# A change to a kernel

A Trainium2 kernel in raw Bass. Each change is traced through the code before it is run; then its result is given, and at the end why.

## The inputs

From the reference program:

~~~python
kernel_name = 'mk_adaln_d2_jaxref_r8_39e927'
~~~

The reference program's inputs, by name, type and shape:

~~~text
L0_attn_x: float32 [32, 256, 128]
L0_attn_Wqkv: float32 [1536, 128]
L0_attn_Wo: float32 [128, 512]
L0_ffn_wqkv: float32 [2, 128, 1536]
L0_ffn_q_scale: float32 [2, 64]
L0_ffn_k_scale: float32 [2, 64]
L0_ffn_wo: float32 [2, 512, 128]
L0_ffn_ln_g: float32 [2, 128]
L0_ffn_ln_b: float32 [2, 128]
L0_ffn_w1: float32 [2, 128, 682]
L0_ffn_b1: float32 [2, 682]
L0_ffn_w2: float32 [2, 341, 128]
L0_ffn_b2: float32 [2, 128]
L0_c: float32 [32, 128]
L0_wmod: float32 [128, 768]
L1_attn_W_q: float32 [128, 128]
L1_attn_W_k: float32 [128, 128]
L1_attn_W_v: float32 [128, 128]
L1_attn_W_o: float32 [128, 128]
L1_ffn_w_gate: float32 [352, 128]
L1_ffn_w_up: float32 [352, 128]
L1_ffn_w_down: float32 [128, 352]
L1_c: float32 [32, 128]
L1_wmod: float32 [128, 768]
~~~

## The kernel

This version passes the check below. Parts that the changes do not touch are left out, as marked.

~~~python
from contextlib import ExitStack
import concourse.bass as bass
from concourse import mybir
ALU = mybir.AluOpType
ACT = mybir.ActivationFunctionType
AX_X = mybir.AxisListType.X
F32 = mybir.dt.float32
BF16 = mybir.dt.bfloat16
U32 = mybir.dt.uint32
P = 128
T = 256
NT = T // P
LANES = 2
HEADS, DH = 8, 64
INNER = HEADS * DH
CHEADS, CDH = 16, 8
CHUNKS = INNER // P
DEPTH = 2
HID = 341
HID_ROWS = [128, 128, HID - 256]
FF = 352
FF_ROWS = [128, 128, FF - 256]
BLOCK = 16
WINDOW = 64
N_LN = 6
N_HEADS = 3 * HEADS + CHEADS
N_MOD = 6
QSTEPS = 15
SS_SCALE = 2.0 ** 17
def bank_uses():
    uses = [("x", 0)]
    def norm(k):
        uses.extend([(f"mean{k}", 2), (f"var{k}", 3)])
    def core(first, heads, group):
        for h in range(heads + 2):
            if h < heads:
                uses.append((f"S{first + h}", (first + h) % 2))
            if 1 <= h <= heads:
                uses.append((f"P{first + h - 1}", 2))
            if h >= 2 and (h - 2) % group == 0:
                uses.append((f"O{first + h - 2}", 3))
    norm(0)
    uses += [("A.q0", 0), ("A.q1", 1), ("A.k0", 2), ("A.k1", 3), ("A.v0", 0), ("A.v1", 1)]
    core(0, HEADS, 2)
    uses += [("A.oT0", 0), ("A.oT1", 1), ("A.out", 2)]
    norm(1)
    for l in range(DEPTH):
        uses += [(f"B{l}.{n}", b) for n, b in (("q0", 0), ("q1", 1), ("k0", 2), ("k1", 3), ("v0", 0), ("v1", 1),
                                               ("qT0", 2), ("qT1", 3), ("kT0", 0), ("kT1", 1))]
        core(HEADS * (1 + l), HEADS, 2)
        uses += [(f"B{l}.oT0", 0), (f"B{l}.oT1", 1), (f"B{l}.out", 2)]
        norm(2 + l)
        uses += [(f"B{l}.g01", 0), (f"B{l}.g2", 1), (f"B{l}.a01", 2), (f"B{l}.a2", 3), (f"B{l}.y", 0)]
    norm(4)
    uses += [("C.q", 0), ("C.k", 1), ("C.v", 2)]
    core(3 * HEADS, CHEADS, CHEADS)
    uses += [("C.oT", 0), ("C.out", 1)]
    norm(5)
    uses += [("D.h", 0), ("D.xT", 1), ("D.g0", 2), ("D.g1", 3), ("D.u0", 0), ("D.u1", 1),
             ("D.hT0", 2), ("D.hT1", 3), ("D.out", 0), ("out", 1)]
    return uses
def count_uses(uses):
    total, place = [0] * 4, {}
    for name, b in uses:
        assert name not in place
        place[name] = (b, total[b])
        total[b] += 1
    return place, total
def adaln_program(nc, a, out, n_batch):
    ctx = ExitStack()
    with ctx:
        build(nc, ctx, a, out, n_batch)
def build(nc, ctx, a, out, n_batch):
    def sb(name, shape, dt=F32):
        return ctx.enter_context(nc.sbuf_tensor(name, shape, dt))
    def per_lane(name, shape, dt=F32):
        return [sb(f"{name}_{L}", shape, dt) for L in range(LANES)]
    def sem(name):
        return ctx.enter_context(nc.semaphore(name))
    def lane_sem(name):
        return [sem(f"{name}_{L}") for L in range(LANES)]
# ... lines 82 to 110 left out
    eps_col = sb("eps_col", [P, 1])
    ss_bias = sb("ss_bias", [P, 1])
    x_in = per_lane("x_in", [P, NT, P])
    x_out = per_lane("x_out", [P, NT, P])
# ... lines 115 to 118 left out
    centred = per_lane("centred", [P, T])
    square = per_lane("square", [P, T])
    rstd = per_lane("rstd", [P, T])
# ... lines 122 to 126 left out
    negmax = per_lane("negmax", [P, 2, NT])
    probs = per_lane("probs", [P, 2, 2 * T])
    probsT = per_lane("probsT", [P, 2, 2 * T])
    rz = per_lane("rz", [P, 2 * CHEADS])
    o = per_lane("o", [P, NT, INNER])
    oT = per_lane("oT", [P, CHUNKS, T])
    qk_cos = per_lane("qk_cos", [P, 4, INNER])
    qk_sin = per_lane("qk_sin", [P, 2, INNER])
    qk_ss = per_lane("qk_ss", [P, 4, HEADS])
    k_heads = per_lane("k_heads", [P, CHEADS, T])
    q_c = per_lane("q_c", [P, 2, T])
    k_c = per_lane("k_c", [P, 2, T])
    ff_h = per_lane("ff_h", [P, NT * FF])
    ff_s = per_lane("ff_s", [P, 2, NT * FF // BLOCK])
    def beside_heads(first, n):
        return [k_heads[L][:].rearrange("p a n -> p (a n)")[:, first:first + n] for L in range(LANES)]
    def thirds(views):
        return [t.rearrange("p (c t) -> p c t", c=3) for t in views]
    gelu = thirds(beside_heads(0, 3 * T))
# ... lines 146 to 149 left out
    bank = [[ctx.enter_context(nc.psum_tensor(f"bank{L}_{b}", [P, 512], F32)) for b in range(4)]
# ... lines 151 to 157 left out
    x_stored = lane_sem("x_stored")
    out_ready = lane_sem("out_ready")
    mod_ready = lane_sem("mod_ready")
    filled = [[sem(f"filled{b}_{L}") for b in range(4)] for L in range(LANES)]
    taken = [[sem(f"taken{b}_{L}") for b in range(4)] for L in range(LANES)]
    s_centred = lane_sem("s_centred")
    s_square = lane_sem("s_square")
    s_logvar = lane_sem("s_logvar")
    s_rstd = lane_sem("s_rstd")
    s_normed = lane_sem("s_normed")
    s_h = lane_sem("s_h")
    s_x = lane_sem("s_x")
    s_y = lane_sem("s_y")
    s_shift = lane_sem("s_shift")
    s_max = lane_sem("s_max")
    s_rz = lane_sem("s_rz")
    s_o = lane_sem("s_o")
    s_qksq = lane_sem("s_qksq")
    s_qkcs = lane_sem("s_qkcs")
    s_ss = lane_sem("s_ss")
    s_ssclamp = lane_sem("s_ssclamp")
    s_logss = lane_sem("s_logss")
    s_rnorm = lane_sem("s_rnorm")
    s_rotsum = lane_sem("s_rotsum")
    s_rot = lane_sem("s_rot")
    s_gelu = lane_sem("s_gelu")
    s_hid = lane_sem("s_hid")
    s_ropec = lane_sem("s_ropec")
    s_qkc = lane_sem("s_qkc")
    s_kheads = lane_sem("s_kheads")
    s_silu = lane_sem("s_silu")
    s_ffh = lane_sem("s_ffh")
    s_q4 = lane_sem("s_q4")
    def is_filled(L, i, name):
        b, n = place[name]
        return filled[L][b], i * per_batch[b] + n + 1
    def is_taken(L, i, name):
        b, n = place[name]
        return taken[L][b], i * per_batch[b] + n + 1
    def is_free(L, i, name):
        b, n = place[name]
        return taken[L][b], i * per_batch[b] + n
    def ps(L, name):
        return bank[L][place[name][0]]
    def sem_filled(L, name):
        return filled[L][place[name][0]]
    def sem_taken(L, name):
        return taken[L][place[name][0]]
    CORES = [("A", 0, HEADS), ("B0", HEADS, HEADS), ("B1", 2 * HEADS, HEADS), ("C", 3 * HEADS, CHEADS)]
    N_MAX = 2 * 3 * HEADS + CHEADS
    N_NORMS = 3 * HEADS // 2 + 1
    def maxima(g):
        return 2 * min(g + 1, 3 * HEADS) + max(0, g + 1 - 3 * HEADS)
    def fp4(dve, src, dst, L, step_sem, base, n, rows=P):
        v = nc.vector
        nb = n // BLOCK
        def blocks(t):
            return t.rearrange("p (b e) -> p b e", e=BLOCK)
        xn, ab, hi, lo = (t[L][0:rows, 0:n] for t in (ff_n, ff_a, ff_c, ff_d))
        scale, inv = ff_s[L][0:rows, 0, 0:nb], ff_s[L][0:rows, 1, 0:nb]
        def over_block(s):
            return s.unsqueeze(2).broadcast_to([rows, nb, BLOCK])
        v.tensor_reduce(inv, blocks(src), AX_X, ALU.max, apply_absolute_value=True).then_inc(step_sem, 1)
        dve.wait_ge(step_sem, base + 1)
        v.tensor_scalar(scale, inv, 1.0 / 6.0, 1e-12, ALU.mult, ALU.max).then_inc(step_sem, 1)
        dve.wait_ge(step_sem, base + 2)
        v.reciprocal(inv, scale).then_inc(step_sem, 1)
        dve.wait_ge(step_sem, base + 3)
        v.tensor_tensor(blocks(xn), blocks(src), over_block(inv), ALU.mult).then_inc(step_sem, 1)
        dve.wait_ge(step_sem, base + 4)
        v.tensor_scalar(ab.bitcast(U32), xn.bitcast(U32), 0x7FFFFFFF, None, ALU.bitwise_and).then_inc(step_sem, 1)
        dve.wait_ge(step_sem, base + 5)
        v.tensor_scalar(hi, ab, 5.0, 2.0, ALU.is_gt, ALU.mult).then_inc(step_sem, 1)
        v.tensor_scalar(lo, ab, 1.75, None, ALU.is_gt).then_inc(step_sem, 1)
        dve.wait_ge(step_sem, base + 6)
# ... lines 233 to 289 left out
    ALL_LOADED = 16 * n_loads
    block = ctx.enter_context(nc.Block())
    @block.sync
    def _(sp):
        sp.wait_ge(ready_pool, 1)
        for dst, src in setup_loads():
            sp.dma_start(dst, src).then_inc(loaded, 16)
        for L in range(LANES):
            sp.dma_start(x_in[L][:], a["x"][L].rearrange("(t p) e -> p t e", p=P)).then_inc(x_loaded[L], 16)
        with sp.Fori(0, loops - 1) as i:
            for L in range(LANES):
                sp.wait_ge(*is_filled(L, i, "x"))
                sp.dma_start(x_in[L][:], a["x"][bass.ds(LANES * i + LANES + L, 1)].rearrange(
                    "o (t p) e -> p (o t) e", p=P)).then_inc(x_loaded[L], 16)
            for L in range(LANES):
                sp.wait_ge(*is_taken(L, i, "out"))
                sp.dma_start(out[bass.ds(LANES * i + L, 1)].rearrange("o (t p) e -> p (o t) e", p=P),
                             x_out[L][:]).then_inc(x_stored[L], 16)
        for L in range(LANES):
            sp.wait_ge(*is_taken(L, loops - 1, "out"))
            sp.dma_start(out[n_batch - LANES + L].rearrange("(t p) e -> p t e", p=P),
                         x_out[L][:]).then_inc(x_stored[L], 16)
        for L in range(LANES):
            sp.wait_ge(x_stored[L], 16 * loops)
    @block.gpsimd
    def _(pool):
        g = nc.gpsimd
        for l in range(2):
            g.memset(w_nat[l][:, 0:3 * P], 0.0)
        for L in range(LANES):
            last = g.memset(shifted[L][:, 0:1], 0.0)
        last.then_inc(ready_pool, 1)
        pool.wait_ge(ready_dve, SETUP_DVE)
        def rope_b(L, i, l):
            for u in range(4):
                pool.wait_ge(s_qkcs[L], i * 4 * DEPTH + 4 * l + u + 1)
                g.tensor_tensor(qk_cos[L][:, u, :], qk_cos[L][:, u, :], qk_sin[L][:, u % 2, :],
                                ALU.add).then_inc(s_rotsum[L], 1)
            pool.wait_ge(s_rnorm[L], i * DEPTH + l + 1)
            for u in range(4):
                pool.wait_ge(s_rotsum[L], i * 4 * DEPTH + 4 * l + u + 1)
                r = qk_cos[L][:, u, :].rearrange("p (h d) -> p h d", d=DH)
                g.tensor_tensor(r, r, qk_ss[L][:, u, :].unsqueeze(2).broadcast_to([P, HEADS, DH]),
                                ALU.mult).then_inc(s_rot[L], 1)
        def rope_c_heads(L, i):
            pool.wait_ge(s_ropec[L], 2 * i + 1)
            g.tensor_tensor(q_c[L][:, 0, :], q_c[L][:, 0, :], q_c[L][:, 1, :], ALU.add).then_inc(s_qkc[L], 1)
            pool.wait_ge(s_ropec[L], 2 * i + 2)
            g.tensor_tensor(k_c[L][:, 0, :], k_c[L][:, 0, :], k_c[L][:, 1, :], ALU.add).then_inc(s_qkc[L], 1)
            pool.wait_ge(s_qkc[L], 2 * i + 2)
            for h in range(CHEADS):
                g.tensor_scalar(k_heads[L][:, h, :], k_c[L][:, 0, :], head_rows[:, h:h + 1], 1.0,
                                ALU.mult, ALU.mult).then_inc(s_kheads[L], 1)
        with pool.Fori(0, loops) as i:
            for L in range(LANES):
                pool.wait_ge(s_x[L], 5 * i)
                g.tensor_copy(mod[L][:], mod_t[:, bass.ds(LANES * i + L, 1), :].rearrange(
                    "p o m -> p (o m)")).then_inc(mod_ready[L], 1)
            for l in range(DEPTH):
                for L in range(LANES):
                    rope_b(L, i, l)
            for L in range(LANES):
                rope_c_heads(L, i)
    @block.tensor
    def _(pe):
# ... lines 355 to 371 left out
        def norm(L, i, k, src):
            pe.wait_ge(*is_free(L, i, f"mean{k}"))
            mm(ps(L, f"mean{k}")[:, 0:T], mean_w[:], src, start=True, stop=True).then_inc(sem_filled(L, f"mean{k}"), 1)
            pe.wait_ge(s_square[L], i * N_LN + k + 1)
            pe.wait_ge(*is_free(L, i, f"var{k}"))
            mm(ps(L, f"var{k}")[:, 0:T], mean_w[:], square[L][:], start=True, stop=True).then_inc(
                sem_filled(L, f"var{k}"), 1)
        def scores(L, i, core, first, h):
# ... lines 380 to 394 left out
        def blocks_of(core):
            return [(0, 0), (0, 1), (1, 0), (1, 1)] if core == "C" else [(0, 0), (1, 0), (1, 1)]
        def turn_probs(L, i, core, g):
            pe.wait_ge(*is_taken(L, i, f"S{g}"))
            pe.wait_ge(*is_free(L, i, f"P{g}"))
            for n in range(len(blocks_of(core))):
                last = tp(ps(L, f"P{g}")[:, n * P:(n + 1) * P], probs[L][:, g % 2, n * P:(n + 1) * P], ident[:])
            last.then_inc(sem_filled(L, f"P{g}"), 1)
# ... lines 403 to 419 left out
        def attention(i, core, first, heads):
            for h in range(heads + 2):
                for L in range(LANES):
                    if h < heads:
                        scores(L, i, core, first, h)
                    if 1 <= h <= heads:
                        turn_probs(L, i, core, first + h - 1)
                    if h >= 2:
                        weighted_values(L, i, core, first, h - 2)
# ... lines 429 to 442 left out
        def tokens_by_features(L, i, name, src, w):
            t = int(name[-1])
            pe.wait_ge(*is_free(L, i, name))
            mm(ps(L, name)[:, 0:w.shape[-1]], src[:, t * P:(t + 1) * P], w, start=True, stop=True).then_inc(
                sem_filled(L, name), 1)
        with pe.Fori(0, loops) as i:
# ... lines 449 to 476 left out
            for l in range(DEPTH):
# ... lines 478 to 484 left out
                for L in range(LANES):
                    for u, name in enumerate(("qT0", "qT1", "kT0", "kT1")):
                        pe.wait_ge(s_rot[L], i * 4 * DEPTH + 4 * l + u + 1)
                        pe.wait_ge(*is_free(L, i, f"{tag}.{name}"))
                        for c in range(CHUNKS):
# ... lines 490 to 492 left out
                for L in range(LANES):
                    for name in ("qT0", "qT1", "kT0", "kT1"):
                        pe.wait_ge(*is_taken(L, i, f"{tag}.{name}"))
                attention(i, tag, first, HEADS)
                for L in range(LANES):
# ... lines 498 to 501 left out
                for L in range(LANES):
                    pe.wait_ge(s_h[L], N_LN * i + 3 + l)
                    for name, cols, at in (("g01", HID, (0, 1)), ("g2", HID, (2,)), ("a01", 0, (0, 1)), ("a2", 0, (2,))):
                        pe.wait_ge(*is_free(L, i, f"{tag}.{name}"))
# ... lines 506 to 510 left out
                for L in range(LANES):
                    pe.wait_ge(*is_free(L, i, f"{tag}.y"))
                    for c, rows in enumerate(HID_ROWS):
                        pe.wait_ge(s_hid[L], i * 3 * DEPTH + 3 * l + c + 1)
                        last = mm(ps(L, f"{tag}.y")[:, 0:T], w2[0:rows, l, c, :], hid[L][0:rows, c, :],
                                  start=(c == 0), stop=(c == 2))
                    last.then_inc(sem_filled(L, f"{tag}.y"), 1)
            for L in range(LANES):
                pe.wait_ge(s_x[L], 5 * i + 3)
                norm(L, i, 4, xT[L][:])
            for L in range(LANES):
                pe.wait_ge(s_h[L], N_LN * i + 5)
                for name, n in (("C.q", 0), ("C.k", 2)):
                    pe.wait_ge(*is_free(L, i, name))
                    for r in range(2):
                        last = mm(ps(L, name)[:, r * T:(r + 1) * T], w_c[:, n + r, :], hT[L][:], start=True, stop=True)
                    last.then_inc(sem_filled(L, name), 1)
                pe.wait_ge(*is_free(L, i, "C.v"))
                for t in range(NT):
                    last = mm(ps(L, "C.v")[:, t * P:(t + 1) * P], hT[L][:, t * P:(t + 1) * P], w_c[:, 4, :],
                              start=True, stop=True)
                last.then_inc(sem_filled(L, "C.v"), 1)
            for L in range(LANES):
                pe.wait_ge(s_qkc[L], 2 * i + 1)
                pe.wait_ge(*is_taken(L, i, "C.v"))
            attention(i, "C", 3 * HEADS, CHEADS)
            for L in range(LANES):
                pe.wait_ge(s_o[L], N_NORMS * (i + 1))
                pe.wait_ge(*is_free(L, i, "C.oT"))
                for t in range(NT):
                    last = tp(ps(L, "C.oT")[:, t * P:(t + 1) * P], o[L][:, t, 0:P], ident[:])
                last.then_inc(sem_filled(L, "C.oT"), 1)
                pe.wait_ge(*is_taken(L, i, "C.oT"))
                pe.wait_ge(*is_free(L, i, "C.out"))
                mm(ps(L, "C.out")[:, 0:T], w_c[:, 5, :], oT[L][:, 0, :], start=True, stop=True).then_inc(
                    sem_filled(L, "C.out"), 1)
            for L in range(LANES):
                pe.wait_ge(s_x[L], 5 * i + 4)
                norm(L, i, 5, xT[L][:])
            for L in range(LANES):
                pe.wait_ge(s_h[L], N_LN * i + 6)
                pe.wait_ge(*is_free(L, i, "D.h"))
                for t in range(NT):
                    last = tp(ps(L, "D.h")[:, t * P:(t + 1) * P], hT[L][:, t * P:(t + 1) * P], ident[:])
                last.then_inc(sem_filled(L, "D.h"), 1)
            for L in range(LANES):
# ... lines 557 to 560 left out
                last.then_inc(sem_filled(L, "D.xT"), 1)
                pe.wait_ge(*is_taken(L, i, "D.xT"))
                for w, what in ((wg_q, "g"), (wu_q, "u")):
                    for t in range(NT):
                        tokens_by_features(L, i, f"D.{what}{t}", oT[L][:, 0, :], w[:])
            for L in range(LANES):
# ... lines 567 to 574 left out
                for t in range(NT):
                    pe.wait_ge(*is_taken(L, i, f"D.hT{t}"))
                for c, rows in enumerate(FF_ROWS):
                    last = mm(ps(L, "D.out")[:, 0:T], wd_q[0:rows, c, :], hT_q[L][0:rows, c, :],
# ... lines 579 to 584 left out
                    last = tp(ps(L, "out")[:, t * P:(t + 1) * P], xT[L][:, t * P:(t + 1) * P], ident[:])
                last.then_inc(sem_filled(L, "out"), 1)
    @block.scalar
    def _(act):
        f = nc.scalar.activation
        act.wait_ge(loaded, ALL_LOADED)
        f(c_t[:], c_t[:], ACT.Silu).then_inc(ready_act, 1)
        f(wqkv_a[:, 0:INNER], wqkv_a[:, 0:INNER], ACT.Copy, scale=DH ** -0.5).then_inc(ready_act, 1)
        act.wait_ge(ready_dve, SETUP_DVE)
        def norm(L, i, k, gain, bias, dst):
            act.wait_ge(s_centred[L], i * N_LN + k + 1)
            f(square[L][:], centred[L][:], ACT.Square).then_inc(s_square[L], 1)
            act.wait_ge(*is_filled(L, i, f"var{k}"))
            f(rstd[L][:], ps(L, f"var{k}")[:, 0:T], ACT.Ln, bias=eps_col[:]).then_inc(sem_taken(L, f"var{k}"), 1)
            act.wait_ge(*is_taken(L, i, f"var{k}"))
            f(rstd[L][:], rstd[L][:], ACT.Exp, scale=-0.5).then_inc(s_rstd[L], 1)
            act.wait_ge(s_normed[L], i * N_LN + k + 1)
            f(dst, centred[L][:], ACT.Identity, bias=bias, scale=gain).then_inc(s_h[L], 1)
        def exps(L, i, core, g):
            name = f"S{g}"
            act.wait_ge(s_max[L], i * N_MAX + maxima(g))
            wide = (T, 2 * T) if core == "C" else (P, 3 * P)
            at = 0
            for t in range(NT):
                last = f(probs[L][:, g % 2, at:wide[t]], ps(L, name)[:, at:wide[t]], ACT.Exp,
                         bias=negmax[L][:, g % 2, t:t + 1])
                at = wide[t]
            last.then_inc(sem_taken(L, name), 1)
        def probs_turned(L, i, core, g):
            n = 2 * T if core == "C" else 3 * P
            act.wait_ge(*is_filled(L, i, f"P{g}"))
            f(probsT[L][:, g % 2, 0:n], ps(L, f"P{g}")[:, 0:n], ACT.Copy).then_inc(sem_taken(L, f"P{g}"), 1)
        def attention(i, core, first, heads):
            for h in range(heads + 1):
                for L in range(LANES):
                    if h < heads:
                        exps(L, i, core, first + h)
                    if h >= 1:
                        probs_turned(L, i, core, first + h - 1)
        def values(L, i, tag):
            for t in range(NT):
                act.wait_ge(*is_filled(L, i, f"{tag}.v{t}"))
                f(v_ab[L][:, t, :, 0:DH], ps(L, f"{tag}.v{t}")[:].rearrange("p (h d) -> p h d", d=DH),
                  ACT.Copy).then_inc(sem_taken(L, f"{tag}.v{t}"), 1)
        def out_turned(L, i, tag):
            for t in range(NT):
                act.wait_ge(*is_filled(L, i, f"{tag}.oT{t}"))
                f(oT[L][:, :, t * P:(t + 1) * P], ps(L, f"{tag}.oT{t}")[:].rearrange("p (c n) -> p c n", c=CHUNKS),
                  ACT.Copy).then_inc(sem_taken(L, f"{tag}.oT{t}"), 1)
        def mod_col(L, n):
            return mod[L][:, n:n + 1]
        with act.Fori(0, loops) as i:
            for L in range(LANES):
                act.wait_ge(mod_ready[L], i + 1)
                norm(L, i, 0, mod_col(L, 1), mod_col(L, 0), hT[L][:])
            for L in range(LANES):
                values(L, i, "A")
            attention(i, "A", 0, HEADS)
            for L in range(LANES):
                out_turned(L, i, "A")
            for L in range(LANES):
                norm(L, i, 1, mod_col(L, 4), mod_col(L, 3), yT[L][:])
            for l in range(DEPTH):
                tag, first = CORES[1 + l][0:2]
                for L in range(LANES):
                    for u, name in enumerate(("q0", "q1", "k0", "k1")):
                        n = i * 4 * DEPTH + 4 * l + u
                        act.wait_ge(*is_filled(L, i, f"{tag}.{name}"))
                        if u >= 2:
                            act.wait_ge(s_ss[L], n - 1)
                        f(qk_sq[L][:, u % 2, :], ps(L, f"{tag}.{name}")[:], ACT.Square).then_inc(s_qksq[L], 1)
                    values(L, i, tag)
                for L in range(LANES):
                    act.wait_ge(s_ssclamp[L], i * DEPTH + l + 1)
                    f(qk_ss[L][:], qk_ss[L][:], ACT.Ln, scale=SS_SCALE).then_inc(s_logss[L], 1)
                    act.wait_ge(s_logss[L], i * DEPTH + l + 1)
                    f(qk_ss[L][:], qk_ss[L][:], ACT.Exp, scale=-0.5, bias=ss_bias[:]).then_inc(s_rnorm[L], 1)
                for L in range(LANES):
                    for dst, what in ((qT[L], "qT"), (kT[L], "kT")):
                        for t in range(NT):
                            name = f"{tag}.{what}{t}"
                            act.wait_ge(*is_filled(L, i, name))
                            f(dst[:, :, t * P:(t + 1) * P], ps(L, name)[:].rearrange("p (c n) -> p c n", c=CHUNKS),
                              ACT.Copy).then_inc(sem_taken(L, name), 1)
                attention(i, tag, first, HEADS)
                for L in range(LANES):
                    out_turned(L, i, tag)
                for L in range(LANES):
                    norm(L, i, 2 + l, ln_g[:, l:l + 1], ln_b[:, l:l + 1], hT[L][:])
                for L in range(LANES):
                    for name, at in (("g01", (0, 1)), ("g2", (2,))):
                        act.wait_ge(*is_filled(L, i, f"{tag}.{name}"))
                        for n, c in enumerate(at):
                            rows = HID_ROWS[c]
                            last = f(gelu[L][0:rows, c, :], ps(L, f"{tag}.{name}")[0:rows, n * T:(n + 1) * T], ACT.Gelu,
                                     bias=b1g[0:rows, l, c:c + 1])
                        last.then_inc(sem_taken(L, f"{tag}.{name}"), 1)
            for L in range(LANES):
                norm(L, i, 4, mod_col(L, N_MOD + 1), mod_col(L, N_MOD), hT[L][:])
            for L in range(LANES):
                act.wait_ge(*is_filled(L, i, "C.v"))
                f(v_c[L][:, :, :, 0:CDH], ps(L, "C.v")[:, 0:T].rearrange("p (t h d) -> p t h d", t=NT, d=CDH),
                  ACT.Copy).then_inc(sem_taken(L, "C.v"), 1)
            attention(i, "C", 3 * HEADS, CHEADS)
            for L in range(LANES):
                act.wait_ge(*is_filled(L, i, "C.oT"))
                f(oT[L][:, 0, :], ps(L, "C.oT")[:, 0:T], ACT.Copy).then_inc(sem_taken(L, "C.oT"), 1)
            for L in range(LANES):
                norm(L, i, 5, mod_col(L, N_MOD + 4), mod_col(L, N_MOD + 3), hT[L][:])
            for L in range(LANES):
                act.wait_ge(*is_filled(L, i, "D.xT"))
                f(oT[L][:, 0, :], ps(L, "D.xT")[:, 0:T], ACT.Copy).then_inc(sem_taken(L, "D.xT"), 1)
            for L in range(LANES):
                for t in range(NT):
                    act.wait_ge(*is_filled(L, i, f"D.g{t}"))
                    f(ff_a[L][:, t * FF:(t + 1) * FF], ps(L, f"D.g{t}")[:, 0:FF], ACT.Silu).then_inc(
                        sem_taken(L, f"D.g{t}"), 1)
            for L in range(LANES):
                for t in range(NT):
                    act.wait_ge(*is_filled(L, i, f"D.hT{t}"))
                    for c, rows in enumerate(FF_ROWS):
                        last = f(hT_q[L][0:rows, c, t * P:(t + 1) * P], ps(L, f"D.hT{t}")[0:rows, c * P:(c + 1) * P],
                                 ACT.Copy)
                    last.then_inc(sem_taken(L, f"D.hT{t}"), 1)
            for L in range(LANES):
                if True:
                    act.wait_ge(*is_filled(L, i, "out"))
                    act.wait_ge(x_stored[L], 16 * i)
                    f(x_out[L][:], ps(L, "out")[:, 0:T].rearrange("p (t e) -> p t e", t=NT), ACT.Copy).then_inc(
                        sem_taken(L, "out"), 1)
    @block.vector
    def _(dve):
        v = nc.vector
        done = 0
        v.memset(mean_w[:], 1.0 / P)
        v.memset(eps_col[:], 1e-5)
        v.memset(ss_bias[:], 0.5 * float(__import__("math").log(SS_SCALE)))
        for L in range(LANES):
            v.memset(v_ab[L][:, :, :, DH:DH + 1], 1.0)
            v.memset(v_c[L][:, :, :, CDH:CDH + 1], 1.0)
        dve.wait_ge(loaded, ALL_LOADED)
        for l in range(DEPTH):
            for t in range(NT):
                v.tensor_tensor(xpos[:, l, t], xpos[:, l, t], head_scale[:, l], ALU.mult)
        dve.wait_ge(ready_pe, 1)
        for l in range(2):
# ... lines 731 to 741 left out
        dve.wait_ge(ready_dve, 2)
        v.scalar_tensor_tensor(size, size, -1.0, size, ALU.mult, ALU.max).then_inc(ready_dve, 1)
        dve.wait_ge(ready_dve, 3)
        v.tensor_scalar(size, size, 0.25, None, ALU.max).then_inc(ready_dve, 1)
        dve.wait_ge(ready_dve, 4)
        v.scalar_tensor_tensor(sign, sign, -1.0, size, ALU.add, ALU.mult).then_inc(ready_dve, 1)
        dve.wait_ge(ready_dve, 5)
        v.tensor_copy(gates[:, :, :, 2], sign).then_inc(ready_dve, 1)
        for n, (w, cols, L) in enumerate(((w_nat[0], 3 * P, 0), (w_nat[1], 3 * P, 0), (ff_h[1], FF, 0))):
# ... lines 751 to 755 left out
        v.tensor_copy(wu_q[:], bank[0][3][:, 0:FF])
        for c, rows in enumerate(FF_ROWS):
            last = v.tensor_copy(wd_q[0:rows, c, :], bank[1][0][0:rows, c * P:(c + 1) * P])
        last.then_inc(ready_dve, 1)
        def norm(L, i, k, src):
            dve.wait_ge(*is_filled(L, i, f"mean{k}"))
            v.tensor_tensor(centred[L][:], src, ps(L, f"mean{k}")[:, 0:T], ALU.subtract).then_inc(
                s_centred[L], 1)
            v.engine_nop().then_inc(sem_taken(L, f"mean{k}"), 1)
            dve.wait_ge(s_rstd[L], i * N_LN + k + 1)
            v.tensor_tensor(centred[L][:], centred[L][:], rstd[L][:], ALU.mult).then_inc(s_normed[L], 1)
        def row_max(L, i, core, g):
            name = f"S{g}"
            dve.wait_ge(*is_filled(L, i, name))
            if core == "C":
                v.tensor_reduce(negmax[L][:, g % 2, :], ps(L, name)[:].rearrange("p (t n) -> p t n", t=NT), AX_X,
                                ALU.max, negate=True).then_inc(s_max[L], 1)
            else:
                v.tensor_reduce(negmax[L][:, g % 2, 0:1], ps(L, name)[:, 0:P], AX_X, ALU.max,
                                negate=True).then_inc(s_max[L], 1)
                v.tensor_reduce(negmax[L][:, g % 2, 1:2], ps(L, name)[:, P:3 * P], AX_X, ALU.max,
                                negate=True).then_inc(s_max[L], 1)
        def normalise(L, i, core, first, h, n_norm):
            group, w = (CHEADS, CDH + 1) if core == "C" else (2, DH + 1)
            name = f"O{first + h - group + 1}"
            dve.wait_ge(*is_filled(L, i, name))
            acc = ps(L, name)[:, 0:group * NT * w].rearrange("p (h t w) -> p h t w", t=NT, w=w)
            recip = rz[L][:, 0:group * NT].rearrange("p (h t) -> p h t", t=NT)
# ... lines 784 to 790 left out
            last.then_inc(s_o[L], 1)
            v.engine_nop().then_inc(sem_taken(L, name), 1)
        def attention(i, core, first, heads, n_norm):
            group = CHEADS if core == "C" else 2
            for h in range(heads + 2):
                for L in range(LANES):
                    if h < heads:
                        row_max(L, i, core, first + h)
                    if h >= 2 and (h - 2) % group == group - 1:
                        normalise(L, i, core, first, h - 2, n_norm + (h - 2) // group)
        def shift(L, i, n_y, n):
            dve.wait_ge(s_y[L] if n_y else s_h[L], 4 * i + n_y if n_y else i * N_LN + 2)
            v.tensor_copy(shifted[L][0:P // 2, 0:T], yT[L][0:P // 2, :])
            v.tensor_copy(shifted[L][P // 2:P, 1:T + 1], yT[L][P // 2:P, :]).then_inc(s_shift[L], 1)
        with dve.Fori(0, loops) as i:
            for L in range(LANES):
                dve.wait_ge(*is_filled(L, i, "x"))
                v.tensor_copy(xT[L][:], ps(L, "x")[:, 0:T]).then_inc(s_x[L], 1)
                v.engine_nop().then_inc(sem_taken(L, "x"), 1)
            for L in range(LANES):
                dve.wait_ge(s_x[L], 5 * i + 1)
                norm(L, i, 0, xT[L][:])
            for L in range(LANES):
                for dst, pe_t, what in ((qT[L], pe_q, "q"), (kT[L], pe_k, "k")):
                    for n in range(2):
                        name = f"A.{what}{n}"
                        dve.wait_ge(*is_filled(L, i, name))
                        v.tensor_tensor(dst[:, 2 * n:2 * n + 2, :], ps(L, name)[:].rearrange("p (c t) -> p c t", c=2),
                                        pe_t[:].unsqueeze(1).broadcast_to([P, 2, T]), ALU.add).then_inc(
                                            sem_taken(L, name), 1)
            attention(i, "A", 0, HEADS, 0)
            for L in range(LANES):
                dve.wait_ge(*is_filled(L, i, "A.out"))
                v.scalar_tensor_tensor(xT[L][:], ps(L, "A.out")[:, 0:T], mod[L][:, 2:3], xT[L][:],
                                       ALU.mult, ALU.add).then_inc(s_x[L], 1)
                v.engine_nop().then_inc(sem_taken(L, "A.out"), 1)
            for L in range(LANES):
                dve.wait_ge(s_x[L], 5 * i + 2)
                norm(L, i, 1, xT[L][:])
            for l in range(DEPTH):
# ... lines 831 to 833 left out
                for L in range(LANES):
                    for u, name in enumerate(("q0", "q1", "k0", "k1")):
# ... lines 836 to 839 left out
                        def table(n, lo, hi):
                            return xpos[:, l, t, n, lo:hi].unsqueeze(1).broadcast_to([P, HEADS, hi - lo])
# ... lines 842 to 846 left out
                            dve.wait_ge(s_rotsum[L], at - 1)
                        v.tensor_tensor(sin[:, :, 0:half], src[:, :, half:DH], table(2 * which + 1, 0, half), ALU.mult)
                        v.tensor_tensor(sin[:, :, half:DH], src[:, :, 0:half], table(2 * which + 1, half, DH),
                                        ALU.mult).then_inc(s_qkcs[L], 1)
                        v.tensor_reduce(qk_ss[L][:, u, :], qk_sq[L][:, u % 2, :].rearrange("p (h d) -> p h d", d=DH),
                                        AX_X, ALU.add).then_inc(s_ss[L], 1)
                        v.engine_nop().then_inc(sem_taken(L, f"{tag}.{name}"), 1)
                    dve.wait_ge(s_ss[L], (i * DEPTH + l + 1) * 4)
                    v.tensor_scalar(qk_ss[L][:], qk_ss[L][:], 1e-24, None, ALU.max).then_inc(s_ssclamp[L], 1)
                attention(i, tag, first, HEADS, (1 + l) * HEADS // 2)
                for L in range(LANES):
                    dve.wait_ge(*is_filled(L, i, f"{tag}.out"))
                    v.tensor_tensor(yT[L][:], ps(L, f"{tag}.out")[:, 0:T], yT[L][:], ALU.add).then_inc(s_y[L], 1)
                    v.engine_nop().then_inc(sem_taken(L, f"{tag}.out"), 1)
                for L in range(LANES):
                    shift(L, i, 2 * l + 1, 2 * l + 1)
                for L in range(LANES):
                    dve.wait_ge(s_shift[L], 4 * i + 2 * l + 2)
                    norm(L, i, 2 + l, shifted[L][:, 0:T])
                for L in range(LANES):
                    for name, at in (("a01", (0, 1)), ("a2", (2,))):
                        dve.wait_ge(*is_filled(L, i, f"{tag}.{name}"))
                        dve.wait_ge(*is_taken(L, i, f"{tag}.{'g01' if at[0] == 0 else 'g2'}"))
                        for n, c in enumerate(at):
                            rows = HID_ROWS[c]
                            v.scalar_tensor_tensor(hid[L][0:rows, c, :], ps(L, f"{tag}.{name}")[0:rows, n * T:(n + 1) * T],
                                                   b1a[0:rows, l, c:c + 1], gelu[L][0:rows, c, :], ALU.add,
                                                   ALU.mult).then_inc(s_hid[L], 1)
                        v.engine_nop().then_inc(sem_taken(L, f"{tag}.{name}"), 1)
                for L in range(LANES):
                    dve.wait_ge(*is_filled(L, i, f"{tag}.y"))
                    v.scalar_tensor_tensor(yT[L][:], ps(L, f"{tag}.y")[:, 0:T], b2[:, l:l + 1], yT[L][:],
                                           ALU.add, ALU.add).then_inc(s_y[L], 1)
                    v.engine_nop().then_inc(sem_taken(L, f"{tag}.y"), 1)
            for L in range(LANES):
                dve.wait_ge(s_y[L], 4 * i + 4)
                v.scalar_tensor_tensor(xT[L][:], yT[L][:], mod[L][:, 5:6], xT[L][:], ALU.mult,
                                       ALU.add).then_inc(s_x[L], 1)
            for L in range(LANES):
                dve.wait_ge(s_x[L], 5 * i + 3)
                norm(L, i, 4, xT[L][:])
            for L in range(LANES):
                for dst, name, n in ((q_c[L], "C.q", 0), (k_c[L], "C.k", 2)):
                    dve.wait_ge(*is_filled(L, i, name))
                    v.tensor_tensor(dst[:], ps(L, name)[:].rearrange("p (r t) -> p r t", r=2), rope_c[:, n:n + 2, :],
                                    ALU.mult).then_inc(s_ropec[L], 1)
                    v.engine_nop().then_inc(sem_taken(L, name), 1)
            attention(i, "C", 3 * HEADS, CHEADS, 3 * HEADS // 2)
            for L in range(LANES):
                dve.wait_ge(*is_filled(L, i, "C.out"))
                v.scalar_tensor_tensor(xT[L][:], ps(L, "C.out")[:, 0:T], mod[L][:, N_MOD + 2:N_MOD + 3], xT[L][:],
                                       ALU.mult, ALU.add).then_inc(s_x[L], 1)
                v.engine_nop().then_inc(sem_taken(L, "C.out"), 1)
            for L in range(LANES):
                dve.wait_ge(s_x[L], 5 * i + 4)
                norm(L, i, 5, xT[L][:])
            for L in range(LANES):
                dve.wait_ge(*is_filled(L, i, "D.h"))
                fp4(dve, ps(L, "D.h")[:, 0:T], ff_h[L][:, 0:T], L, s_q4[L], 2 * QSTEPS * i, T)
                v.engine_nop().then_inc(sem_taken(L, "D.h"), 1)
            for L in range(LANES):
                for t in range(NT):
                    dve.wait_ge(*is_filled(L, i, f"D.u{t}"))
                    dve.wait_ge(*is_taken(L, i, f"D.g{t}"))
                    v.tensor_tensor(ff_h[L][:, t * FF:(t + 1) * FF], ps(L, f"D.u{t}")[:, 0:FF],
                                    ff_a[L][:, t * FF:(t + 1) * FF], ALU.mult).then_inc(sem_taken(L, f"D.u{t}"), 1)
                for t in range(NT):
                    dve.wait_ge(*is_taken(L, i, f"D.u{t}"))
                fp4(dve, ff_h[L][:], ff_h[L][:], L, s_q4[L], 2 * QSTEPS * i + QSTEPS, NT * FF)
            for L in range(LANES):
                dve.wait_ge(*is_filled(L, i, "D.out"))
                v.scalar_tensor_tensor(xT[L][:], ps(L, "D.out")[:, 0:T], mod[L][:, N_MOD + 5:N_MOD + 6], xT[L][:],
                                       ALU.mult, ALU.add).then_inc(s_x[L], 1)
                v.engine_nop().then_inc(sem_taken(L, "D.out"), 1)
MOD_READY = 6
FP4_WEIGHTS_READY = MOD_READY + 3 * QSTEPS
SETUP_DVE = FP4_WEIGHTS_READY + 1
SETUP_ACT = 2
def shape_constants():
# ... lines 926 to 934 left out
    before = np.where(i + P <= j + WINDOW, zero, off)
# ... lines 936 to 954 left out
    cosc = np.tile(np.repeat(np.cos(ang).T, 2, 0), (CHEADS, 1))
    sinc = np.tile((np.stack([-np.sin(ang), np.sin(ang)], -1).reshape(T, CDH)).T, (CHEADS, 1))
# ... lines 957 to 978 left out
def prepare(inputs, bacc):
# ... lines 980 to 986 left out
    for name, v in {**laid_out(inputs), **consts}.items():
        v = np.ascontiguousarray(v)
        arrays[f"in_{name}"] = v
        aps[name] = nc.dram_tensor(f"in_{name}", v.shape, mybir.dt.from_np(v.dtype), kind="ExternalInput").ap()
    n_batch = aps["x"].shape[0]
    out = nc.dram_tensor("out_x", (n_batch, T, P), F32, kind="ExternalOutput").ap()
    adaln_program(nc, aps, out, n_batch)
    return nc, arrays
def kernel(**inputs):
    import concourse.bacc as bacc
    from concourse.bass_utils import run_bass_kernel_spmd
    nc, arrays = prepare(inputs, bacc)
    result = run_bass_kernel_spmd(nc, [arrays], core_ids=[0])
    return result.results[0]["out_x"]
~~~

## The check

Each version is built for the chip and then run in the instruction-level simulator with its race detector on. The run must end, and the outputs must be finite and agree with the reference within bounds. A version can fail by a data race, a semaphore race, a deadlock, NaN or inf, wrong values, a read of memory that it has not written, or a refusal by the build. The simulator fills memory that was never written with NaN and refuses most reads of bytes that still belong to an earlier tile. The race detector takes semaphore waits and drains, with what follows from them, as order. Queue order serves between TensorE's matmuls and transposes, except in the row-tile case below; on another engine it does not order a compute instruction's write after an earlier compute instruction's read, whatever the distance. It also counts as data races, when nothing orders them, two engines on one PSUM bank and 32-partition quadrant, reads included; two matmuls from different row tiles of one tiling mode into one bank and quadrant; and two Pool instructions in which different Q7 cores both read or both write the same 16 partitions, the cores being counted from each operand's start partition. A wait on an engine's compute instruction covers its earlier compute instructions. Most reads of SBUF or PSUM bytes last written under another tensor's name are refused, padding included.

## Change 1, to the kernel above

~~~diff
--- before.py
+++ after.py
@@ -1,3 +1,4 @@
+import math
 from contextlib import ExitStack
 import concourse.bass as bass
 from concourse import mybir
@@ -26,6 +27,7 @@
 N_HEADS = 3 * HEADS + CHEADS
 N_MOD = 6
 QSTEPS = 15
+EXP_LN_SET = 6
 SS_SCALE = 2.0 ** 17
 def bank_uses():
     uses = [("x", 0)]
@@ -133,6 +135,7 @@
     qk_cos = per_lane("qk_cos", [P, 4, INNER])
     qk_sin = per_lane("qk_sin", [P, 2, INNER])
     qk_ss = per_lane("qk_ss", [P, 4, HEADS])
+    qk_rn = per_lane("qk_rn", [P, 4, HEADS])
     k_heads = per_lane("k_heads", [P, CHEADS, T])
     q_c = per_lane("q_c", [P, 2, T])
     k_c = per_lane("k_c", [P, 2, T])
@@ -164,6 +167,8 @@
     s_square = lane_sem("s_square")
     s_logvar = lane_sem("s_logvar")
     s_rstd = lane_sem("s_rstd")
+    s_rstd2 = lane_sem("s_rstd2")
+    s_newton = lane_sem("s_newton")
     s_normed = lane_sem("s_normed")
     s_h = lane_sem("s_h")
     s_x = lane_sem("s_x")
@@ -177,6 +182,8 @@
     s_ss = lane_sem("s_ss")
     s_ssclamp = lane_sem("s_ssclamp")
     s_logss = lane_sem("s_logss")
+    s_rnorm0 = lane_sem("s_rnorm0")
+    s_rnorm_step = lane_sem("s_rnorm_step")
     s_rnorm = lane_sem("s_rnorm")
     s_rotsum = lane_sem("s_rotsum")
     s_rot = lane_sem("s_rot")
@@ -329,14 +336,14 @@
             for u in range(4):
                 pool.wait_ge(s_rotsum[L], i * 4 * DEPTH + 4 * l + u + 1)
                 r = qk_cos[L][:, u, :].rearrange("p (h d) -> p h d", d=DH)
-                g.tensor_tensor(r, r, qk_ss[L][:, u, :].unsqueeze(2).broadcast_to([P, HEADS, DH]),
+                g.tensor_tensor(r, r, qk_rn[L][:, u, :].unsqueeze(2).broadcast_to([P, HEADS, DH]),
                                 ALU.mult).then_inc(s_rot[L], 1)
         def rope_c_heads(L, i):
             pool.wait_ge(s_ropec[L], 2 * i + 1)
+            g.tensor_tensor(k_c[L][:, 0, :], k_c[L][:, 0, :], k_c[L][:, 1, :], ALU.add).then_inc(s_qkc[L], 1)
+            pool.wait_ge(s_ropec[L], 2 * i + 2)
+            pool.wait_ge(s_qkc[L], 2 * i + 1)
             g.tensor_tensor(q_c[L][:, 0, :], q_c[L][:, 0, :], q_c[L][:, 1, :], ALU.add).then_inc(s_qkc[L], 1)
-            pool.wait_ge(s_ropec[L], 2 * i + 2)
-            g.tensor_tensor(k_c[L][:, 0, :], k_c[L][:, 0, :], k_c[L][:, 1, :], ALU.add).then_inc(s_qkc[L], 1)
-            pool.wait_ge(s_qkc[L], 2 * i + 2)
             for h in range(CHEADS):
                 g.tensor_scalar(k_heads[L][:, h, :], k_c[L][:, 0, :], head_rows[:, h:h + 1], 1.0,
                                 ALU.mult, ALU.mult).then_inc(s_kheads[L], 1)
@@ -520,7 +527,7 @@
                 norm(L, i, 4, xT[L][:])
             for L in range(LANES):
                 pe.wait_ge(s_h[L], N_LN * i + 5)
-                for name, n in (("C.q", 0), ("C.k", 2)):
+                for name, n in (("C.k", 2), ("C.q", 0)):
                     pe.wait_ge(*is_free(L, i, name))
                     for r in range(2):
                         last = mm(ps(L, name)[:, r * T:(r + 1) * T], w_c[:, n + r, :], hT[L][:], start=True, stop=True)
@@ -531,7 +538,7 @@
                               start=True, stop=True)
                 last.then_inc(sem_filled(L, "C.v"), 1)
             for L in range(LANES):
-                pe.wait_ge(s_qkc[L], 2 * i + 1)
+                pe.wait_ge(s_qkc[L], 2 * i + 2)
                 pe.wait_ge(*is_taken(L, i, "C.v"))
             attention(i, "C", 3 * HEADS, CHEADS)
             for L in range(LANES):
@@ -591,13 +598,18 @@
         f(c_t[:], c_t[:], ACT.Silu).then_inc(ready_act, 1)
         f(wqkv_a[:, 0:INNER], wqkv_a[:, 0:INNER], ACT.Copy, scale=DH ** -0.5).then_inc(ready_act, 1)
         act.wait_ge(ready_dve, SETUP_DVE)
+        def exp_and_log_tables():
+            nc.scalar.add_instruction(mybir.InstLoadActFuncSet(
+                name=nc.get_next_instruction_name(), act_func_set_id=EXP_LN_SET, engine=mybir.EngineType.Activation))
         def norm(L, i, k, gain, bias, dst):
             act.wait_ge(s_centred[L], i * N_LN + k + 1)
             f(square[L][:], centred[L][:], ACT.Square).then_inc(s_square[L], 1)
             act.wait_ge(*is_filled(L, i, f"var{k}"))
-            f(rstd[L][:], ps(L, f"var{k}")[:, 0:T], ACT.Ln, bias=eps_col[:]).then_inc(sem_taken(L, f"var{k}"), 1)
-            act.wait_ge(*is_taken(L, i, f"var{k}"))
+            f(rstd[L][:], ps(L, f"var{k}")[:, 0:T], ACT.Ln, bias=eps_col[:]).then_inc(s_logvar[L], 1)
+            act.wait_ge(s_logvar[L], i * N_LN + k + 1)
             f(rstd[L][:], rstd[L][:], ACT.Exp, scale=-0.5).then_inc(s_rstd[L], 1)
+            act.wait_ge(s_rstd[L], i * N_LN + k + 1)
+            f(square[L][:], rstd[L][:], ACT.Square).then_inc(s_rstd2[L], 1)
             act.wait_ge(s_normed[L], i * N_LN + k + 1)
             f(dst, centred[L][:], ACT.Identity, bias=bias, scale=gain).then_inc(s_h[L], 1)
         def exps(L, i, core, g):
@@ -634,6 +646,7 @@
         def mod_col(L, n):
             return mod[L][:, n:n + 1]
         with act.Fori(0, loops) as i:
+            exp_and_log_tables()
             for L in range(LANES):
                 act.wait_ge(mod_ready[L], i + 1)
                 norm(L, i, 0, mod_col(L, 1), mod_col(L, 0), hT[L][:])
@@ -656,9 +669,9 @@
                     values(L, i, tag)
                 for L in range(LANES):
                     act.wait_ge(s_ssclamp[L], i * DEPTH + l + 1)
-                    f(qk_ss[L][:], qk_ss[L][:], ACT.Ln, scale=SS_SCALE).then_inc(s_logss[L], 1)
+                    f(qk_rn[L][:], qk_ss[L][:], ACT.Ln, scale=SS_SCALE).then_inc(s_logss[L], 1)
                     act.wait_ge(s_logss[L], i * DEPTH + l + 1)
-                    f(qk_ss[L][:], qk_ss[L][:], ACT.Exp, scale=-0.5, bias=ss_bias[:]).then_inc(s_rnorm[L], 1)
+                    f(qk_rn[L][:], qk_rn[L][:], ACT.Exp, scale=-0.5, bias=ss_bias[:]).then_inc(s_rnorm0[L], 1)
                 for L in range(LANES):
                     for dst, what in ((qT[L], "qT"), (kT[L], "kT")):
                         for t in range(NT):
@@ -679,6 +692,7 @@
                             last = f(gelu[L][0:rows, c, :], ps(L, f"{tag}.{name}")[0:rows, n * T:(n + 1) * T], ACT.Gelu,
                                      bias=b1g[0:rows, l, c:c + 1])
                         last.then_inc(sem_taken(L, f"{tag}.{name}"), 1)
+                exp_and_log_tables()
             for L in range(LANES):
                 norm(L, i, 4, mod_col(L, N_MOD + 1), mod_col(L, N_MOD), hT[L][:])
             for L in range(LANES):
@@ -707,18 +721,17 @@
                                  ACT.Copy)
                     last.then_inc(sem_taken(L, f"D.hT{t}"), 1)
             for L in range(LANES):
-                if True:
-                    act.wait_ge(*is_filled(L, i, "out"))
-                    act.wait_ge(x_stored[L], 16 * i)
-                    f(x_out[L][:], ps(L, "out")[:, 0:T].rearrange("p (t e) -> p t e", t=NT), ACT.Copy).then_inc(
-                        sem_taken(L, "out"), 1)
+                act.wait_ge(*is_filled(L, i, "out"))
+                act.wait_ge(x_stored[L], 16 * i)
+                f(x_out[L][:], ps(L, "out")[:, 0:T].rearrange("p (t e) -> p t e", t=NT), ACT.Copy).then_inc(
+                    sem_taken(L, "out"), 1)
     @block.vector
     def _(dve):
         v = nc.vector
         done = 0
         v.memset(mean_w[:], 1.0 / P)
         v.memset(eps_col[:], 1e-5)
-        v.memset(ss_bias[:], 0.5 * float(__import__("math").log(SS_SCALE)))
+        v.memset(ss_bias[:], 0.5 * math.log(SS_SCALE))
         for L in range(LANES):
             v.memset(v_ab[L][:, :, :, DH:DH + 1], 1.0)
             v.memset(v_c[L][:, :, :, CDH:CDH + 1], 1.0)
@@ -762,8 +775,16 @@
             v.tensor_tensor(centred[L][:], src, ps(L, f"mean{k}")[:, 0:T], ALU.subtract).then_inc(
                 s_centred[L], 1)
             v.engine_nop().then_inc(sem_taken(L, f"mean{k}"), 1)
-            dve.wait_ge(s_rstd[L], i * N_LN + k + 1)
-            v.tensor_tensor(centred[L][:], centred[L][:], rstd[L][:], ALU.mult).then_inc(s_normed[L], 1)
+            n = 3 * (i * N_LN + k)
+            dve.wait_ge(s_rstd2[L], i * N_LN + k + 1)
+            v.scalar_tensor_tensor(square[L][:], ps(L, f"var{k}")[:, 0:T], 1e-5, square[L][:], ALU.add,
+                                   ALU.mult).then_inc(s_newton[L], 1)
+            v.tensor_tensor(centred[L][:], centred[L][:], rstd[L][:], ALU.mult).then_inc(s_newton[L], 1)
+            dve.wait_ge(s_newton[L], n + 1)
+            v.tensor_scalar(square[L][:], square[L][:], -0.5, 1.5, ALU.mult, ALU.add).then_inc(s_newton[L], 1)
+            v.engine_nop().then_inc(sem_taken(L, f"var{k}"), 1)
+            dve.wait_ge(s_newton[L], n + 3)
+            v.tensor_tensor(centred[L][:], centred[L][:], square[L][:], ALU.mult).then_inc(s_normed[L], 1)
         def row_max(L, i, core, g):
             name = f"S{g}"
             dve.wait_ge(*is_filled(L, i, name))
@@ -853,6 +874,17 @@
                         v.engine_nop().then_inc(sem_taken(L, f"{tag}.{name}"), 1)
                     dve.wait_ge(s_ss[L], (i * DEPTH + l + 1) * 4)
                     v.tensor_scalar(qk_ss[L][:], qk_ss[L][:], 1e-24, None, ALU.max).then_inc(s_ssclamp[L], 1)
+                for L in range(LANES):
+                    n = 3 * (i * DEPTH + l)
+                    ss, y = qk_ss[L][:], qk_rn[L][:]
+                    dve.wait_ge(s_rnorm0[L], i * DEPTH + l + 1)
+                    v.tensor_tensor(ss, ss, y, ALU.mult).then_inc(s_rnorm_step[L], 1)
+                    dve.wait_ge(s_rnorm_step[L], n + 1)
+                    v.tensor_tensor(ss, ss, y, ALU.mult).then_inc(s_rnorm_step[L], 1)
+                    dve.wait_ge(s_rnorm_step[L], n + 2)
+                    v.tensor_scalar(ss, ss, -0.5, 1.5, ALU.mult, ALU.add).then_inc(s_rnorm_step[L], 1)
+                    dve.wait_ge(s_rnorm_step[L], n + 3)
+                    v.tensor_tensor(y, y, ss, ALU.mult).then_inc(s_rnorm[L], 1)
                 attention(i, tag, first, HEADS, (1 + l) * HEADS // 2)
                 for L in range(LANES):
                     dve.wait_ge(*is_filled(L, i, f"{tag}.out"))
@@ -886,7 +918,7 @@
                 dve.wait_ge(s_x[L], 5 * i + 3)
                 norm(L, i, 4, xT[L][:])
             for L in range(LANES):
-                for dst, name, n in ((q_c[L], "C.q", 0), (k_c[L], "C.k", 2)):
+                for dst, name, n in ((k_c[L], "C.k", 2), (q_c[L], "C.q", 0)):
                     dve.wait_ge(*is_filled(L, i, name))
                     v.tensor_tensor(dst[:], ps(L, name)[:].rearrange("p (r t) -> p r t", r=2), rope_c[:, n:n + 2, :],
                                     ALU.mult).then_inc(s_ropec[L], 1)
~~~

### Trace

1. The hunks, in order.
   - `import math`, `EXP_LN_SET = 6`: host names.
   - `qk_rn` per lane, [128, 4, 8] F32: 128 bytes per partition per lane.
   - New semaphores per lane: `s_rstd2`, `s_newton`, `s_rnorm0`, `s_rnorm_step`.
   - Pool `rope_b`: the final multiply reads `qk_rn` instead of `qk_ss`.
   - Pool `rope_c_heads`: k sum first, then q sum. The wait on `s_qkc` 2i+1 sits before the q sum.
   - PE: C.k issued before C.q; the wait before core C rises to `s_qkc` 2i+2.
   - ACT: `exp_and_log_tables()` at the loop start and after each layer's Gelu.
   - ACT `norm`: Ln increments `s_logvar` instead of taken(var); rstd squared goes into `square`, with `s_rstd2`.
   - ACT layer B: Ln and Exp go into `qk_rn`; Exp increments `s_rnorm0`.
   - ACT tail: `if True` removed. `ss_bias` uses `math.log`.
   - DVE `norm`: a Newton step over `square`, bank 3 and `centred`; it releases var.
   - DVE layer B: a new two-lane loop after the q/k loop updates `qk_ss` and `qk_rn` and increments `s_rnorm`.
   - DVE core C: k before q.

2. Norm, `square`. Does ACT overwrite it while PE still reads it? The second Square follows `act.wait_ge(*is_filled(L, i, f"var{k}"))` in the queue, and PE's matmul over `square` increments that on completion. The overwrite is ordered. DVE then waits `s_rstd2` at i*6+k+1 before its `scalar_tensor_tensor`. The next norm's first Square comes after ACT waited `s_normed`, whose producer reads `square` last. Closed.

3. Norm counts. With i=0, k=0, n=0: the `scalar_tensor_tensor` raises `s_newton` to 1, the `centred` product to 2, and the `tensor_scalar` to 3. The wait for 1 precedes the in-place `tensor_scalar`, and the wait for 3 precedes `centred`*`square`. The second norm has n=3, and i=1, k=5 has n=33, that is 11 norms of 3. The counts agree. The arithmetic is y(1.5 - 0.5(v+eps)y²), which is right for an inverse root.

4. Bank 3. ACT's Ln reads it, then DVE reads it after `s_rstd2`, which ACT increments after waiting `s_logvar`. The two reads do not overlap. taken(var) is incremented once, by the `engine_nop` behind the read. That nop follows `dve.wait_ge(s_newton[L], n + 1)`, so the PSUM read has finished. The operand mix is one PSUM tensor and one SBUF tensor; the Trainium skill's PSUM page allows one PSUM tensor input on VectorE. Closed.

5. `rstd`. Ln of the next norm writes it after ACT waited `s_normed`. That increment lies behind DVE's read of `rstd` and, through `s_rstd2`, behind ACT's own Square of it. The in-place Exp waits `s_logvar`, and Square waits `s_rstd`. Closed.

6. `qk_rn` and `qk_ss`. ACT writes all of `qk_rn` before DVE reads it (`s_rnorm0`), and Pool reads it after `s_rnorm`. `s_rnorm_step` takes 1, 2, 3 at i=0, l=0, and n=3 at l=1. The arithmetic is again a Newton step. Data order inside one lane holds. The next-layer write by ACT follows its waits on the filled kT banks, which follow `s_rot`.

7. The producer of `s_rnorm` has moved from ACT to DVE, so the question is where in DVE's queue it stands. The new `for L in range(LANES):` is at the same depth as the q/k loop and follows it. DVE therefore runs lane 0 u=0..3 and clamp, lane 1 u=0..3 and clamp, and only then lane 0's Newton step with `then_inc(s_rnorm[L], 1)`. Does lane 1's q/k work need anything that waits on `s_rnorm[0]`?

8. Pool's queue runs `for L in range(LANES): rope_b(L, i, l)`. For lane 0 it issues four sums incrementing `s_rotsum[0]`, then `pool.wait_ge(s_rnorm[L], i * DEPTH + l + 1)`, then four multiplies. Only after that does lane 1's `rope_b` start and its first increment of `s_rotsum[1]` appear. No other printed instruction increments `s_rotsum[1]`.

9. DVE in lane 1 holds `dve.wait_ge(s_rotsum[L], at - 1)`. Its guard and the definition of `at` are in lines 842 to 846 and 836 to 839, left out. What must it say? `qk_sin` has two slots, and Pool reads `qk_sin[L][:, u % 2, :]`. At u=2 DVE rewrites slot 0, which Pool's sum u=0 reads, so protecting that slot needs `s_rotsum` of at least base+1. With `at` = base+u the printed `at - 1` gives 1 at u=2 and 2 at u=3, exactly that; ACT's printed twin uses the same form, `n - 1` when `u >= 2`.

10. By hand, i=0, l=0.
    - DVE finishes lane 0: at u=2 and u=3 Pool has supplied `s_rotsum[0]` 1 and 2, since those sums need only `s_qkcs[0]`. The clamp sets `s_ssclamp[0]`=1.
    - Pool finishes `s_rotsum[0]`=4 and stops at `s_rnorm[0]` >= 1, now 0.
    - ACT works through lane 1's squares and values. These need lane 1's `s_ss` up to 2 and the v banks, which DVE's u=0 and u=1 free. It then gives `s_logss[0]` and `s_rnorm0[0]`=1.
    - DVE in lane 1 completes u=0 and u=1, then at u=2 waits for `s_rotsum[1]` >= 1, now 0.
    - Pool cannot reach lane 1 until `s_rnorm[0]`=1; DVE cannot reach lane 0's Newton step until it passes lane 1's u=2.

11. Can another engine break this cycle? Before the change, `s_rnorm[0]` came from ACT's Exp, and ACT reached it without lane 1's u=2 on DVE, as step 10 shows, so Pool was released. Now ACT's Exp raises only `s_rnorm0[0]`, and the sole increment of `s_rnorm[0]` is behind DVE's blocked wait. The cycle has two members, DVE and Pool, and stays closed on every schedule.

12. Core C, briefly. Pool sums k at `s_ropec` 2i+1, which DVE's swapped loop supplies for k first. `k_heads` reads `k_c` behind the wait on `s_qkc` 2i+1, and PE's wait 2i+2 covers the q sum. PE's swapped fills go to separate banks, 1 and 0, each with its own free wait. No fault.

13. The table loads name set 6. The Trainium skill does not say which functions that id holds, so nothing is concluded there.

14. Weighing: the norm rewrite, the new buffer and core C close. The placement of lane 0's `s_rnorm` increment behind lane 1's `s_rotsum` wait forms a DVE-Pool cycle in the first trip, first layer. The unseen pieces of that wait are its guard and the definition of `at`, and the two-slot `qk_sin` requires it at u=2. The forecast is a deadlock.

Verdict before the run: it deadlocks (chance of passing: 4 in 100).

### Result

The version deadlocked.

~~~text
DeadlockException: Deadlock detected!
simulate(): machine quiescent with 18 timeline(s) still parked — deadlock:
  core 0 I-220: parked on SemWait { wait: SyncWait { sync_type: semaphore, id: 171, ant_name: Some("s_rnorm_0"), wait_mode: sem_ge_reg, wait_value: None, wait_reg: Some("Pool_tmp_191") }, receive_overhead_ns: 8 }
  core 0 I-2853: parked on SemWait { wait: SyncWait { sync_type: semaphore, id: 164, ant_name: Some("s_ssclamp_1"), wait_mode: sem_ge_reg, wait_value: None, wait_reg: Some("Activation_tmp_2846") }, receive_overhead_ns: 8 }
  core 0 I-4066: parked on SemWait { wait: SyncWait { sync_type: semaphore, id: 174, ant_name: Some("s_rotsum_1"), wait_mode: sem_ge_reg, wait_value: None, wait_reg: Some("DVE_tmp_4009") }, receive_overhead_ns: 7 }
[cut]
~~~

## Trying a fix

Steps 7 to 11 found it: I-220 is Pool on s_rnorm_0, I-4066 DVE on s_rotsum_1, and I-2853 ACT on s_ssclamp_1, behind that DVE wait; the rest is cut. Pool must issue both lanes' sums before either s_rnorm wait; moving DVE's Newton step earlier deadlocks against ACT.

~~~diff
--- before.py
+++ after.py
@@ -333,4 +333,5 @@
                 g.tensor_tensor(qk_cos[L][:, u, :], qk_cos[L][:, u, :], qk_sin[L][:, u % 2, :],
                                 ALU.add).then_inc(s_rotsum[L], 1)
+        def rope_b_scale(L, i, l):
             pool.wait_ge(s_rnorm[L], i * DEPTH + l + 1)
             for u in range(4):
@@ -356,4 +357,6 @@
                 for L in range(LANES):
                     rope_b(L, i, l)
+                for L in range(LANES):
+                    rope_b_scale(L, i, l)
             for L in range(LANES):
                 rope_c_heads(L, i)
~~~

Lane 1's sums now need only s_qkcs_1, so DVE passes lane 1, raises s_ssclamp_1 and reaches both Newton steps; ACT's Exps need nothing later. Each lane's counts keep their order, no semaphore or buffer is added, and every multiply still waits for its own sum and s_rnorm. The left-out lines, and a race or wrong value that the early deadlock hid in the norm or core C, remain the risk. Chance of passing: 88 in 100.

The patched version passed the check.

The run confirms that the split of `rope_b` cures the deadlock and hides no second fault; the patched version was not run on a chip. It gives up lane 0's multiplies ahead of lane 1's sums. "Must" is too strong, and moving the Newton step earlier does not always deadlock. Put directly behind lane 0's clamp, it does: ACT reaches lane 0's Exp only after lane 1's squares, which need DVE's lane 1 work, unless ACT's Ln and Exp move forward too. Put ahead of lane 1's `s_rotsum` wait at u=2, it would find `s_rnorm0[0]` raised, since ACT's park on `s_ssclamp_1` lies past lane 0's Exp. The placement ahead of lane 1's `s_rotsum` wait at u=2 was not run. "Need only s_qkcs_1" is false: lane 1's sums also queue behind lane 0's.

## Why change 1 failed

The rule comes from the code: each queue stops at its unmet wait, so an increment comes no earlier than the waits ahead of it. In the passing kernel ACT's Exp gave `s_rnorm[0]`, and nothing ahead of it needed DVE to pass lane 1's u=2. A chip would hang as well; the Trainium skill's page on hangs lists unsatisfiable semaphore waits as a cause (not run).

The trace in hindsight. The forecast of a deadlock was right, and steps 7 to 11 decided it. Recounted: n=33 at i=1, k=5; `qk_rn` 128 bytes; `s_ss[1]` up to 2 lets ACT reach lane 0's Exp, as its park in lane 1 confirms. Step 9 guessed `at` = base+u and the guard from left-out lines; the message confirms that DVE waits there, not the value. On step 13, the patched version keeps the loads of table set 6 and passes, so the check finds no fault in them; this does not show which functions the set holds on a chip.

To carry over. When a semaphore's increment moves to another engine's queue, list the waits ahead of it there, across all lanes, and check that none needs work queued behind the consumer's wait on that same semaphore.
